# A change to a kernel

A Trainium2 kernel in raw Bass. Each change is traced through the code before it is run; then its result is given, and at the end why.

## The inputs

The reference program's inputs, by name, type and shape:

~~~text
x: float32 [64, 32, 256]
ctx_1024: float32 [64, 257, 256]
mask_BxS2_bf1: bool [64, 257]
L0_xattn_ln_x_g: float32 [256]
L0_xattn_ln_x_b: float32 [256]
L0_xattn_ln_l_g: float32 [256]
L0_xattn_ln_l_b: float32 [256]
L0_xattn_qn_g: float32 [64]
L0_xattn_kn_g: float32 [64]
L0_xattn_Wq: float32 [256, 1024]
L0_xattn_Wkv: float32 [256, 2048]
L0_xattn_Wout: float32 [1024, 256]
L0_xattn_bout: float32 [256]
L0_attn_Wq: float32 [256, 256]
L0_attn_Wk: float32 [256, 256]
L0_attn_Wv: float32 [256, 256]
L0_attn_Wo: float32 [256, 256]
L0_attn_qn_w: float32 [16]
L0_attn_kn_w: float32 [16]
L0_ffn_gate_w: float32 [256, 64]
L0_ffn_shared_gate_w: float32 [256, 1]
L0_ffn_shared_gate_up_w: float32 [256, 1024]
L0_ffn_shared_down_w: float32 [512, 256]
L0_ffn_expert_gate_up_w: float32 [64, 256, 256]
L0_ffn_expert_down_w: float32 [64, 128, 256]
L1_xattn_wq: float32 [256, 16, 64]
L1_xattn_wk: float32 [256, 16, 64]
L1_xattn_wv: float32 [256, 16, 64]
L1_xattn_wo: float32 [16, 64, 256]
L1_xattn_bo: float32 [256]
L1_attn_c_attn_w: float32 [768, 256]
L1_attn_c_attn_b: float32 [768]
L1_attn_q2l_w: float32 [32, 16]
L1_attn_q2l_b: float32 [32]
L1_attn_kv2l_w: float32 [32, 16]
L1_attn_kv2l_b: float32 [32]
L1_attn_l2o_w: float32 [16, 32]
L1_attn_l2o_b: float32 [16]
L1_attn_wqk_w: float32 [32, 32]
L1_attn_wqk_b: float32 [32]
L1_attn_cproj_w: float32 [256, 256]
L1_attn_cproj_b: float32 [256]
L1_ffn_weight: float32 [256, 256]
L1_ffn_aux_weight1: float32 [256, 256]
L1_ffn_aux_weight2: float32 [256, 256]
L1_ffn_bias: float32 [256]
~~~

## The kernel

This version passes the check below. Parts that the changes do not touch are left out, as marked.

~~~python
from collections import namedtuple
from contextlib import ExitStack, contextmanager
import numpy as np
import concourse.bass as bass
from concourse import mybir
F32 = mybir.dt.float32
BF16 = mybir.dt.bfloat16
U32 = mybir.dt.uint32
F32R = mybir.dt.float32r
U8 = mybir.dt.uint8
ALU = mybir.AluOpType
ACT = mybir.ActivationFunctionType
AX = mybir.AxisListType
P = 128
B, S, D = 64, 32, 256
NT = B * S // P
BT = P // S
FC = D // P
H, DH = 16, 64
INNER = H * DH
NP_ = INNER // P
CTX = 257
KF = 2
LEFT = CTX - KF * P
GB = 8
NG = B // GB
GT = GB * S
HC = H // BT
# ... lines 29 to 32 left out
PARTS = 3
# ... lines 34 to 36 left out
class Kit:
    def __init__(self, nc, ctx, dram):
        self.nc, self.dram, self.used = nc, dram, []
        self.all = ctx.enter_context(nc.psum_tensor("banks", [P, 8, 512], F32))
        self.bank = [self.all[:, 2 * i:2 * i + 2, :] for i in range(4)]
        self.X = ctx.enter_context(nc.sbuf_tensor("residual", [P, NT, D], F32))
        self.ident = ctx.enter_context(nc.sbuf_tensor("ident", [P, P], F32))
        self.ident16 = ctx.enter_context(nc.sbuf_tensor("ident16", [P, P], BF16))
# ... lines 45 to 56 left out
    def psum(self, i):
        return self.bank[i // 2][:, i % 2, :]
# ... lines 59 to 72 left out
def row_stats(nc, dve, rows, stats, mean_var, stats_done, aggr_done, base=0):
# ... lines 74 to 82 left out
class Norm:
    def __init__(self, kit, stage, stack):
        self.kit, self.nc = kit, kit.nc
# ... lines 86 to 95 left out
    def root(self, pool, first, count, calls):
        pool.wait_ge(self.s.kept, first + count)
        part = slice(first, first + count)
# ... lines 99 to 101 left out
    def rows(self, out, n, rstd=None):
# ... lines 103 to 115 left out
def past(engine, sem, value):
    if not isinstance(value, int) or value > 0:
        engine.wait_ge(sem, value)
class KeyedFront:
    RB, QB, KEYS = 4, 4, 4
    ROWS = KF * P
    TAIL = S + LEFT
    NK = ROWS + TAIL
    def __init__(self, kit, stack, stage, weights):
        self.kit, self.weights = kit, weights
        ROWS, NK = self.ROWS, self.NK
        self.m = kit.buffers(
            stack, q=([P, self.QB, NP_, S], F32), kT=([P, 2, NP_, NK], F32), mask=([P, 2, NK], BF16), one=([P, P], BF16), tails=([P, 2, D], F32R),
            raw=([P, 2, KF, D], F32), stats=([P, KF, 6], F32), mv=([P, 2, KF, 2], F32), rstd=([P, 2, KF], F32), rows=([P, self.RB, KF, D], F32),
# ... lines 130 to 136 left out
    def raw(self, engine, n, j):
# ... lines 138 to 145 left out
        for at, rows in ((0, d.lat_hi_b[n]), (S, d.lat_lo_b[n]), (2 * S, d.lat_hi_b[n]), (PARTS * S, d.last_parts[n])):
            engine.dma_start(self.m.tails[at:at + rows.shape[0], j % 2, :].bitcast(F32), rows).then_inc(self.stack_in[j % 2], 16)
def keyed_vector(front, dve):
    kit, nc, m, s, wk = front.kit, front.kit.nc, front.m, front.s, front.weights.mk
    RB, KEYS, ROWS, NK = front.RB, front.KEYS, front.ROWS, front.NK
# ... lines 151 to 176 left out
    def keys(n, k, i, banks=key_bank):
# ... lines 178 to 187 left out
def keyed_pool(front, pool):
    kit, nc, m, s, wk = front.kit, front.kit.nc, front.m, front.s, front.weights.mk
    RB, KEYS, ROWS, NK = front.RB, front.KEYS, front.ROWS, front.NK
# ... lines 191 to 206 left out
def keyed_scalar(front, act):
    kit, nc, m, s, wk = front.kit, front.kit.nc, front.m, front.s, front.weights.mk
    RB, KEYS, ROWS, NK = front.RB, front.KEYS, front.ROWS, front.NK
# ... lines 210 to 233 left out
def keyed_tensor(front, pe):
    kit, nc, m, s, wk = front.kit, front.kit.nc, front.m, front.s, front.weights.mk
    RB, KEYS, ROWS, NK = front.RB, front.KEYS, front.ROWS, front.NK
    rows_bank, norm_bank, key_bank, raw_in = front.rows_bank, front.norm_bank, front.key_bank, front.raw_in
    def rows_T(n, b):
        pe.wait_ge(s.rows, (n + 1) * KF)
        past(pe, s.x_lo, n)
        if not isinstance(n, int) or n >= 3:
            pe.wait_ge(s.mix1, n + (-3))
        for f in range(FC):
            for t in range(KF):
                mm = nc.tensor.transpose(rows_bank[:, f * ROWS + t * P:f * ROWS + (t + 1) * P], m.rows[:, b, t, f * P:(f + 1) * P], kit.ident[:])
        mm.then_inc(s.rT_ps, 1)
    def keys(n, k, i, banks=key_bank):
# ... lines 248 to 293 left out
    return named(dict(rows_T=rows_T, keys=keys, key_sums=key_sums, sums_T=sums_T, norms_T=norms_T, spread=spread))
def latent_queries(kit, cross, front, ahead):
    nc, d = kit.nc, kit.dram
    X = kit.X
    XP = 4
# ... lines 299 to 302 left out
    with kit.stage() as st:
        m = kit.buffers(
# ... lines 305 to 309 left out
            qT=([P, 2, BT, NP_, S], F32), kT=([P, 2, BT, NP_, S], F32), last=([B, D], F32), mvl=([B, 1, 2], F32), rl=([B, 1], F32),
# ... lines 311 to 313 left out
        s = kit.sems("lat", "w_in wk_in last_in valid_in half set ident16 stats aggr eps r1 r1sq var2 r2 r gain cent ln_ready hi lo lnT_ps lnT k_ps k_sq k_copied kss "
                     "q_ps q_sq q_copied qss rq_scaled rq rk_scaled rk qh kh qT_ps qT_low qT_high kT_ps kT last_cent passed lastn last_hi last3 lastT_ps lastT kl_ps kl_sq "
                     "kl_copied kl_ss rkl_scaled rkl klh klT_ps klT masked mask_out last_out sel_in high split")
        x_in = kit.several("lat", "x_in", XP)
        ln_stored, qT_stored, kT_stored = kit.pair("lat", "ln_stored"), kit.pair("lat", "qT_stored"), kit.pair("lat", "kT_stored")
        def past(engine, sem, value):
            if not isinstance(value, int) or value > 0:
                engine.wait_ge(sem, value)
        with nc.Block(no_gpsimd_drain=True) as block:
            @block.sync
            def _(sp):
                x_tiles = d.x.rearrange("(t p) d -> p t d", p=P)
                def rows(i):
                    part = slice(i * NT // XP, (i + 1) * NT // XP)
# ... lines 328 to 376 left out
            def _(dve):
# ... lines 378 to 387 left out
                def variances(tiles, count):
                    part = slice(tiles.start, tiles.stop)
# ... lines 390 to 393 left out
                def roots(tiles, count):
                    part = slice(tiles.start, tiles.stop)
# ... lines 396 to 521 left out
            def _(pool):
# ... lines 523 to 527 left out
                def first_roots(tiles, calls):
                    part = slice(tiles.start, tiles.stop)
                    hold(pool, s.aggr, tiles.stop, s.passed)
                    inv_root(nc, pool, kit.neg_half[:, 0:len(tiles)], m.r1[:, part], m.mv[:, part, 1], 1.0, LN_EPS, ALU.add, s.eps, calls + 1, s.r1)
                def second_roots(tiles, calls, count):
                    part = slice(tiles.start, tiles.stop)
# ... lines 534 to 583 left out
            def _(act):
                f = keyed_scalar(front, act)
                def rows_T(n, k):
                    act.wait_ge(s.lnT_ps, n + 1)
                    nc.scalar.copy(m.lnT[:, k].rearrange("p f t -> p (f t)"), kit.psum(0)[:, 0:FC * P]).then_inc(s.lnT, 1)
# ... lines 589 to 610 left out
                def keys_T(n, k, stores):
                    act.wait_ge(kT_stored[k], stores * 16)
                    for i, bank in enumerate((1, 6)):
                        act.wait_ge(s.kT_ps, n * 2 + (i + 1))
                        nc.scalar.copy(m.kT[:, k, :, i * HP:(i + 1) * HP, :], kit.psum(bank).rearrange("p (a b t) -> p b a t", a=HP, b=BT)).then_inc(s.kT, 1)
# ... lines 616 to 673 left out
            def _(pe):
# ... lines 675 to 677 left out
                def rows_T(n, k):
                    pe.wait_ge(s.ln_ready, n + 1)
                    past(pe, s.lnT, n)
                    for f in range(FC):
                        mm = nc.tensor.transpose(kit.psum(0)[:, f * P:(f + 1) * P], m.ln[:, k, f * P:(f + 1) * P], kit.ident[:])
                    mm.then_inc(s.lnT_ps, 1)
                def product(lhsT, rows, bank, w, done):
                    for half in range(2):
                        for f in range(FC):
                            mm = nc.tensor.matmul(kit.psum(bank + half)[0:rows, :], lhsT[:, f, :], w[:, f, half * 512:(half + 1) * 512], start=(f == 0), stop=(f == FC - 1))
                    mm.then_inc(done, 1)
# ... lines 689 to 705 left out
                def keys_T(n, k):
                    pe.wait_ge(s.kh, n + 1)
                    columns(m.key[:, k, 0:HP * P], 1, P, s.kT_ps)
                    pe.wait_ge(s.qT_low, n + 1)
                    columns(m.key[:, k, HP * P:INNER], 6, P, s.kT_ps)
# ... lines 711 to 779 left out
class CrossWeights:
    def __init__(self, kit, stack, stage, keyed):
        self.kit, self.keyed = kit, keyed
        self.m = kit.buffers(stack, wv=([P, FC, INNER], F32), wo=([P, NP_, D], F32), bo=([P, D], F32))
        if keyed:
            self.mk = kit.buffers(stack, wk_hi=([P, FC, INNER], F32R), wk_lo=([P, FC, INNER], F32R), sel=([P, 2, P], BF16),
                                  g_x=([P, D], F32), b_x=([P, D], F32), heads=([P, 2, S], F32))
            self.loaded, self.count = kit.semaphore(f"{stage}_loaded"), 16 * 6
        else:
            self.mp = kit.buffers(stack, wkT=([P, NP_, D], F32))
            self.first, self.first_count = kit.semaphore(f"{stage}_first"), 16 * 2
            self.loaded, self.count = kit.semaphore(f"{stage}_loaded"), 16 * 2
# ... lines 792 to 806 left out
def cross_keyed(kit, stage, weights, front, plain, after):
    nc, d = kit.nc, kit.dram
    X, wm, wk = kit.X, weights.m, weights.mk
    RB, QB, KEYS, ROWS, TAIL, NK = front.RB, front.QB, front.KEYS, front.ROWS, front.TAIL, front.NK
# ... lines 811 to 814 left out
    with kit.stage() as st:
        own = kit.buffers(
            st, oT=([P, NP_, GT], F32), mix=([P, FC, H, GT], F32), r_hi=([P, 2, KF, D], F32R), r_lo=([P, 2, KF, D], F32R),
            score=([P, HC, NK], F32), top=([P, HC], F32), ntop=([P, HC], F32), mass=([P, HC], F32), rmass=([P, HC], F32),
# ... lines 819 to 822 left out
        score, prob_bank, mix_bank = [kit.psum(i) for i in range(HC)], [kit.psum(i) for i in range(KF + 1)], [kit.psum(3), kit.psum(4)]
        out_bank = [kit.psum(4), kit.psum(5)]
        def place(h):
            return BT * (2 * (h // 8) + h % 2) + h // 2 % BT
# ... lines 827 to 832 left out
        with nc.Block(no_gpsimd_drain=True) as block:
# ... lines 834 to 855 left out
            def _(dve):
# ... lines 857 to 873 left out
                def probs_low(n):
# ... lines 875 to 877 left out
                    part = slice(2 * S, PARTS * S + LEFT)
# ... lines 879 to 961 left out
            def _(act):
# ... lines 963 to 974 left out
                def mixed(n, j):
# ... lines 976 to 1008 left out
            def _(pe):
                f = keyed_tensor(front, pe)
                def scores(n, k, j, loads):
# ... lines 1012 to 1036 left out
                def mix(n, k, f, loads):
                    part = slice(f * P, (f + 1) * P)
                    if f == 0:
                        pe.wait_ge(s.r_lo, n + 1)
                        pe.wait_ge(stack_in[k], loads * 64)
                    terms = [(r[:, k, t, part], p[:, t, :], done, n * KF + (t + 1)) for t, r, p, done in (
                        (0, m.r_hi, m.p_hi, s.p_hi), (0, m.r_lo, m.p_hi, None), (1, m.r_hi, m.p_hi, s.p_hi), (1, m.r_lo, m.p_hi, None),
                        (0, m.r_hi, m.p_lo, s.p_lo), (1, m.r_hi, m.p_lo, s.p_lo))]
                    terms.append((m.tails[:, k, part], m.p_tail[:], s.t_lo, n + 1))
                    for at, (lhsT, rhs, done, count) in enumerate(terms):
                        if f == 0 and done is not None:
                            pe.wait_ge(done, count)
                        mm = nc.tensor.matmul(mix_bank[f], lhsT, rhs, start=(at == 0), stop=(at == len(terms) - 1))
                    mm.then_inc(s.mix_ps, 1)
                def project(g, more):
# ... lines 1052 to 1055 left out
                    for i in range(NP_ // 2):
                        if i >= 2:
                            pe.wait_ge(s.o_dve if i % 2 else s.o_act, g * (NP_ // 4) + i // 2)
                        for pr in (2 * i, 2 * i + 1):
                            for half in range(2):
                                h = 2 * pr + half
                                for f in range(FC):
                                    mm = nc.tensor.matmul(key_bank[i % 2][half * DH:(half + 1) * DH, (pr % 2) * GT:(pr % 2 + 1) * GT],
                                                          wm.wv[:, f, h * DH:(h + 1) * DH], m.mix[:, f, place(h), :], start=(f == 0), stop=(f == FC - 1),
                                                          skip_group_check=True)
# ... lines 1066 to 1103 left out
def cross_plain(kit, stage, kept, weights, w_q, norm, turning, after):
    nc, d = kit.nc, kit.dram
    X, wm, wkT = kit.X, weights.m, weights.mp.wkT
    RB, TB = 4, 4
    HALF = HC // 2
    GN = GT // P
    with kit.stage() as st:
        with ExitStack() as before:
            rotary = RotaryProducts(kit, before, turning)
        m = kit.buffers(
            st, mix=([P, FC, H, GT], F32), qT=([P, NP_, GT], F32), qk=([P, FC, GB, H, S], F32),
# ... lines 1115 to 1125 left out
        score, spread = kit.bank[0:2], kit.bank[2]
# ... lines 1127 to 1133 left out
        def past(engine, sem, value):
            if value > 0:
                engine.wait_ge(sem, value)
# ... lines 1137 to 1141 left out
        with nc.Block(no_gpsimd_drain=True) as block:
# ... lines 1143 to 1162 left out
            def _(dve):
# ... lines 1164 to 1190 left out
                def normed(n, h):
                    k, part = n % 2, slice(h * HALF, (h + 1) * HALF)
# ... lines 1193 to 1327 left out
            def _(act):
                def rows_T(u, tiles):
                    act.wait_ge(s.xlT_ps, u + 1)
                    nc.scalar.copy(m.xlT[:, :, span(tiles)], kit.psum(6).rearrange("p (f t) -> p f t", f=FC)[:, :, span(tiles)]).then_inc(s.xlT, 1)
# ... lines 1332 to 1347 left out
                def mixed(n, j):
# ... lines 1349 to 1395 left out
            def _(pe):
                def rows_T(g, tiles, n):
                    pe.wait_ge(s.xl, g * GN + tiles.stop)
                    past(pe, s.mix0, n)
                    if g == 0:
                        past(pe, s.q_act, 2 * tiles.start)
                    for f in range(FC):
                        for i in tiles:
                            mm = nc.tensor.transpose(kit.psum(6)[:, f * GT + i * P:f * GT + (i + 1) * P], m.xl[:, i, f * P:(f + 1) * P], kit.ident[:])
                    mm.then_inc(s.xlT_ps, 1)
# ... lines 1406 to 1417 left out
                def scores(n, h):
                    j = n % GB
                    if h == 0:
                        pe.wait_ge(rowsT_in[n % TB], uses(n, TB) * 16)
                    for c in range(h * HALF, (h + 1) * HALF):
                        past(pe, s.p, (n - 1) * HC + c + 1)
                        for f in range(FC):
                            mm = nc.tensor.matmul(score[h][:, c - h * HALF, 0:CTX], m.qk[:, f, j, c * BT:(c + 1) * BT, :].rearrange("p h q -> p (h q)"),
                                                  m.rowsT[:, n % TB, f, :], start=(f == 0), stop=(f == FC - 1))
                        mm.then_inc(s.s_ps, 1)
# ... lines 1428 to 1435 left out
                def mix(n):
                    k = n % 2
                    pe.wait_ge(s.r_lo, n + 1)
                    past(pe, s.mix0, n)
                    past(pe, s.mix1, n)
                    for f in range(FC):
                        part = slice(f * P, (f + 1) * P)
                        terms = [(w[:, k, t, part], p[:, t, :], done, n * KF + (t + 1)) for t, w, p, done in (
                            (0, m.r_hi, m.p_hi, s.p_hi), (0, m.r_lo, m.p_hi, None), (1, m.r_hi, m.p_hi, s.p_hi), (1, m.r_lo, m.p_hi, None),
                            (0, m.r_hi, m.p_lo, s.p_lo), (1, m.r_hi, m.p_lo, s.p_lo))]
                        for at, (lhsT, rhs, done, count) in enumerate(terms):
                            if f == 0 and done is not None:
                                pe.wait_ge(done, count)
                            mm = nc.tensor.matmul(kit.bank[3][:, f, :], lhsT, rhs, start=(at == 0), stop=(at == len(terms) - 1))
                        mm.then_inc(s.mix_ps, 1)
# ... lines 1451 to 1470 left out
                def project(g):
                    pe.wait_ge(s.mix0, (g + 1) * GB)
                    pe.wait_ge(s.mix1, (g + 1) * GB)
                    for i in range(NP_ // 2):
                        if i >= 2:
                            pe.wait_ge(s.o_dve if i % 2 else s.o_act, g * (NP_ // 4) + i // 2)
                        for pr in (2 * i, 2 * i + 1):
                            for half in range(2):
                                h = 2 * pr + half
                                for f in range(FC):
                                    mm = nc.tensor.matmul(spread[half * DH:(half + 1) * DH, i % 2, (pr % 2) * GT:(pr % 2 + 1) * GT],
                                                          wm.wv[:, f, h * DH:(h + 1) * DH], m.mix[:, f, h, :], start=(f == 0), stop=(f == FC - 1),
                                                          skip_group_check=True)
# ... lines 1484 to 1533 left out
class PlainWeights:
    rotary = False
    def __init__(self, kit, stack):
        self.kit = kit
        self.m = kit.buffers(stack, w=([P, FC, 3 * D], F32), wo=([P, FC, D], F32), gain=([P, 2], F32))
        self.zeroed, self.loaded, self.count = kit.semaphore("plain_zeroed"), kit.semaphore("plain_loaded"), 16 * (4 + 2 * BT)
# ... lines 1540 to 1549 left out
class RotaryWeights:
    rotary = True
    def __init__(self, kit, stack):
        self.kit = kit
# ... lines 1554 to 1556 left out
        self.zeroed, self.loaded, self.count = kit.semaphore("rotary_zeroed"), kit.semaphore("rotary_loaded"), 16 * (5 + 8)
# ... lines 1558 to 1571 left out
        self.kit, self.out = kit, weights
# ... lines 1573 to 1588 left out
        nc, kit, m, s, w = self.kit.nc, self.kit, self.m, self.s, self.out.m.w
# ... lines 1590 to 1601 left out
        nc, kit, s, w = self.kit.nc, self.kit, self.s, self.out.m.w
# ... lines 1603 to 1607 left out
        nc, kit, m, s = self.kit.nc, self.kit, self.m, self.s
# ... lines 1609 to 1638 left out
        nc, kit, m, s = self.kit.nc, self.kit, self.m, self.s
# ... lines 1640 to 1661 left out
def self_attention(kit, stage, weights, norm, ahead, extra, after):
    nc = kit.nc
    X = kit.X
    rotary, wm = weights.rotary, weights.m
    LS = S ** -0.5
    EV = D // H
    VB = 5
    QK = 1024 if rotary else 512
    GN = GT // P
    with kit.stage() as st:
        m = kit.buffers(
            st, xl=([P, 2, D], F32), xlT=([P, 2, FC, P], F32), qk=([P, 2, 2 * H, S], F32), v=([P, VB, H, S], F32), qT=([P, 2, HC, P], F32), kT=([P, 2, HC, P], F32),
            score=([P, H, S], F32), top=([P, H], F32), prob=([P, H, S], F32), mass=([P, H], F32), rmass=([P, H], F32), pT=([P, 2, H, S], F32), yT=([P, FC, P], F32))
        if rotary:
            r = kit.buffers(st, one=([P, P], BF16), causal=([P, HC, S], BF16),
                            lat=([P, 2 * H, S], F32), turn=([P, 2 * H, S], F32), qrT=([P, 512], F32), qb=([P, 1], F32))
# ... lines 1678 to 1684 left out
        score = kit.all[:, 4:8, 0:P].rearrange("p a (c k) -> p a c k", c=HC)
        mixed = kit.all[:, 4:8, P:P + FC * S].rearrange("p b (f q) -> p b f q", f=FC)
        def place(h):
            return h % BT * HC + h // BT
        def past(engine, sem, value):
            if value > 0:
                engine.wait_ge(sem, value)
# ... lines 1692 to 1694 left out
        with nc.Block(no_gpsimd_drain=True) as block:
# ... lines 1696 to 1699 left out
            def _(dve):
# ... lines 1701 to 1708 left out
                def cosines(n):
                    past(dve, s.kT_ps, n - 1)
                    for done, i in ((0, 1), (1, 0)):
                        dve.wait_ge(s.qk_ps, n * 2 + i + 1)
                        if done:
                            dve.wait_ge(s.lat, n * 2 + 1)
                        nc.vector.tensor_tensor(m.qk[:, n % 2, i * H:(i + 1) * H, :].rearrange("p h (i e) -> p h i e", e=2),
                                                kit.psum(2 + i).rearrange("p (h i e) -> p h i e", h=H, e=2),
                                                wm.cos[:].unsqueeze(1).unsqueeze(3).to_broadcast([P, H, 16, 2]), ALU.mult).then_inc(s.cosed, 1)
                def queries_keys(n):
                    if rotary:
                        dve.wait_ge(s.cosed, n * 2 + 2)
                        dve.wait_ge(s.turned, n * 2 + 2)
                        nc.vector.tensor_tensor(m.qk[:, n % 2], m.qk[:, n % 2], r.turn[:], ALU.add).then_inc(s.qk, 1)
                    else:
                        if n < 2:
                            dve.wait_ge(s.zero, (first_qk, all_qk)[n])
                        dve.wait_ge(s.raw, n + 1)
                        dve.wait_ge(s.rss, n + 1)
                        past(dve, s.kT_ps, n - 1)
                        nc.vector.tensor_tensor(m.qk[:, n % 2, :, 0:16], r.raw[:, n % 2].rearrange("p (h e) -> p h e", e=16),
                                                r.rss[:, n % 2].unsqueeze(2).to_broadcast([P, 2 * H, 16]), ALU.mult).then_inc(s.qk, 1)
                def shifted(n):
                    dve.wait_ge(s.s_ps, n + 1)
                    nc.vector.tensor_reduce(m.top[:].rearrange("p (a c) -> p a c", a=BT), score, AX.X, ALU.max).then_inc(s.top, 1)
                    dve.wait_ge(s.top, n + 1)
                    past(dve, s.p, n)
                    nc.vector.tensor_tensor(m.score[:].rearrange("p (a c) k -> p a c k", a=BT), score,
                                            m.top[:].rearrange("p (a c) -> p a c", a=BT).unsqueeze(3).to_broadcast([P, BT, HC, S]), ALU.subtract).then_inc(s.shift, 1)
                def softmax(n):
# ... lines 1739 to 1745 left out
                    past(dve, s.y_ps, n - 1)
                    nc.vector.transpose(m.pT[:, n % 2].rearrange("p h q -> p (h q)"), m.prob[:].rearrange("p h k -> p (h k)")).then_inc(s.pT, 1)
# ... lines 1748 to 1754 left out
                def step(n, has):
                    if n == -4:
                        constants()
                    if has(1):
                        shifted(n + 1)
                    if has(-1):
                        add(n - 1)
                    if has(1):
                        softmax(n + 1)
                    if has(6):
# ... lines 1765 to 1767 left out
                    if has(3):
                        queries_keys(n + 3)
                    if has(4):
# ... lines 1771 to 1777 left out
                def constants():
                    dve.wait_ge(weights.loaded, weights.count)
                    if rotary:
                        nc.vector.tensor_scalar(r.qb[:], wm.wqkb[:], LS, None, ALU.mult).then_inc(s.qb, 1)
                        nc.vector.tensor_copy(r.causal[:], wm.causal[:].unsqueeze(1).to_broadcast([P, HC, S])).then_inc(s.masked, 1)
# ... lines 1783 to 1786 left out
            def _(pool):
                def inner(n):
                    if rotary:
                        pool.wait_ge(s.lat, n * 2 + 2)
                        past(pool, s.qk, n)
                        lat, turn = (x[:].rearrange("p h (i e) -> p h i e", e=2) for x in (r.lat, r.turn))
                        for e in range(2):
                            nc.gpsimd.tensor_tensor(turn[:, :, :, e], lat[:, :, :, 1 - e], wm.sin[:, e, :].unsqueeze(1).to_broadcast([P, 2 * H, 16]), ALU.mult).then_inc(s.turned, 1)
                    else:
                        pool.wait_ge(s.ss, n + 1)
                        past(pool, s.qk, n - 1)
# ... lines 1798 to 1801 left out
                def step(n, has):
                    if rotary and has(2):
                        bias(n + 2)
                    if has(4):
# ... lines 1806 to 1808 left out
                    if has(-2) and n % GN == 1:
# ... lines 1810 to 1815 left out
                if not rotary:
                    nc.gpsimd.memset(m.qk[:, 0], 0.0).then_inc(s.zero, 1)
                nc.gpsimd.memset(m.v[:, 1:VB], 0.0).then_inc(s.zero, 1)
                if not rotary:
                    nc.gpsimd.memset(m.qk[:, 1], 0.0).then_inc(s.zero, 1)
                steps(step)
            @block.scalar
            def _(act):
                def rows_T(n):
                    act.wait_ge(s.xlT_ps, n + 1)
                    past(act, s.qk_ps, (n - 1) * (2 if rotary else 1))
                    nc.scalar.copy(m.xlT[:, n % 2].rearrange("p f t -> p (f t)"), kit.psum(0)[:, 0:D]).then_inc(s.xlT, 1)
                def inner(n):
                    if rotary:
                        past(act, s.turned, n * 2)
                        for i in range(2):
                            act.wait_ge(s.qk_ps, n * 2 + i + 1)
                            if i == 1:
                                act.wait_ge(s.cosed, n * 2 + 1)
                            nc.scalar.copy(r.lat[:, i * H:(i + 1) * H, :], kit.psum(2 + i).rearrange("p (h l) -> p h l", h=H)).then_inc(s.lat, 1)
                    else:
                        act.wait_ge(s.qk_ps, n + 1)
                        past(act, s.ss, n)
                        nc.scalar.activation(r.sq[:], kit.psum(2), ACT.Square).then_inc(s.sq, 1)
                        past(act, s.qk, n - 1)
                        nc.scalar.copy(r.raw[:, n % 2], kit.psum(2)).then_inc(s.raw, 1)
                def values(n):
                    act.wait_ge(s.v_ps, n + 1)
                    if n < 2:
                        act.wait_ge(s.zero, (first_v, all_v)[n])
                    past(act, s.y_ps, n - VB + 1)
                    src = kit.psum(1)[:, D:2 * D].rearrange("p (a i e) -> p a i e", i=2, e=EV)
                    dst = m.v[:, n % VB].rearrange("p (a i) l -> p a i l", i=2)
                    for i in range(2):
                        nc.scalar.copy(dst[:, :, i, i * EV:(i + 1) * EV], src[:, :, i, :]).then_inc(s.v, 1)
                def queries_T(n):
                    act.wait_ge(s.qT_ps, n + 1)
                    if rotary:
                        past(act, s.qrT_ps, n)
                        nc.scalar.copy(r.qrT[:], kit.psum(2)).then_inc(s.qrT, 1)
                    else:
                        act.wait_ge(s.gain, 1)
                        past(act, s.s_ps, n - 1)
                        nc.scalar.activation(m.qT[:, n % 2].rearrange("p c t -> p (c t)"), kit.psum(2), ACT.Identity, scale=r.gain[:]).then_inc(s.qT, 1)
                def keys_T(n):
                    act.wait_ge(s.kT_ps, n + 1)
                    past(act, s.s_ps, n - 1)
                    nc.scalar.copy(m.kT[:, n % 2].rearrange("p c t -> p (c t)"), kit.psum(3)).then_inc(s.kT, 1)
                def latent_T(n):
                    act.wait_ge(s.qrT_ps, n + 1)
                    if n == 0:
                        act.wait_ge(s.qb, 1)
                    past(act, s.s_ps, n - 1)
                    nc.scalar.activation(m.qT[:, n % 2].rearrange("p c t -> p (c t)"), kit.psum(2), ACT.Identity, bias=r.qb[:], scale=LS).then_inc(s.qT, 1)
                def exps(n):
                    act.wait_ge(s.shift, n + 1)
                    past(act, s.pT, n)
                    nc.scalar.activation(m.prob[:].rearrange("p h k -> p (h k)"), m.score[:].rearrange("p h k -> p (h k)"), ACT.Exp).then_inc(s.p, 1)
                def mix_T(n):
                    act.wait_ge(s.y_ps, n + 1)
                    past(act, s.o_ps, n)
                    nc.scalar.copy(m.yT[:].rearrange("p f (b q) -> p b f q", b=BT), mixed).then_inc(s.yT, 1)
# ... lines 1878 to 1896 stand in the diff
                        extra.second_copy(act)
                steps(step)
            @block.tensor
            def _(pe):
                def rows_T(n):
                    pe.wait_ge(s.xl, n + 1)
                    past(pe, s.xlT, n)
                    for f in range(FC):
                        mm = nc.tensor.transpose(kit.psum(0)[:, f * P:(f + 1) * P], m.xl[:, n % 2, f * P:(f + 1) * P], kit.ident[:])
                    mm.then_inc(s.xlT_ps, 1)
                def product(out, n, columns, bias):
                    if rotary:
                        nc.tensor.matmul(out, r.one[:], wm.b[:, columns], start=True, stop=False)
                    for f in range(FC):
                        mm = nc.tensor.matmul(out, m.xlT[:, n % 2, f, :], w[:, f, columns], start=(f == 0 and not rotary), stop=(f == FC - 1))
                    return mm
                def values(n):
                    pe.wait_ge(s.xlT, n + 1)
# ... lines 1915 to 1976 stand in the diff
                    past(pe, s.x_add, n)
                    for f in range(FC):
# ... lines 1979 to 1999 stand in the diff
                        extra.second_product(pe)
                if rotary:
                    pe.wait_ge(s.one, 1)
                pe.wait_ge(weights.loaded, weights.count)
                steps(step)
class MapWeights:
    def __init__(self, kit, stack):
        self.kit = kit
        self.m = kit.buffers(stack, wT=([P, FC, D], F32), a1T=([P, FC, D], F32), a2=([P, FC, D], F32), b=([P, D], F32), a12=([P, FC, D], F32), w=([P, FC, D], F32))
        self.loaded, self.count = kit.semaphore("map_loaded"), 64
        self.a12_ps, self.a12, self.w_ps, self.w = (kit.semaphore(f"map_{n}") for n in ("a12_ps", "a12", "w_ps", "w"))
        self.bank = [kit.psum(6), kit.psum(7)]
    def load(self, engine):
        m, d = self.m, self.kit.dram
        for sb, src in ((m.wT, d.weightT), (m.a1T, d.aux1T), (m.a2, d.aux2)):
            engine.dma_start(sb[:], src.rearrange("(f p) n -> p f n", p=P)).then_inc(self.loaded, 16)
        engine.dma_start(m.b[:], d.map_b.partition_broadcast(P)).then_inc(self.loaded, 16)
    def product(self, lhsT, rhs, bank, done):
        for i in range(FC):
            for f in range(FC):
                mm = self.kit.nc.tensor.matmul(bank[:, i * D:(i + 1) * D], lhsT[:, f, i * P:(i + 1) * P], rhs[:, f, :], start=(f == 0), stop=(f == FC - 1))
        mm.then_inc(done, 1)
    def first_product(self, pe):
        pe.wait_ge(self.loaded, self.count)
        self.product(self.m.a1T, self.m.a2, self.bank[0], self.a12_ps)
    def second_product(self, pe):
        pe.wait_ge(self.a12, 1)
        self.product(self.m.wT, self.m.a12, self.bank[1], self.w_ps)
# ... lines 2028 to 2033 left out
def tanh_map(kit, weights, norm):
# ... lines 2035 to 2037 left out
    with kit.stage() as st:
        wm = weights.m
        m = kit.buffers(st, xl=([P, TB, D], F32), xlT=([P, TB, FC, P], F32), h=([P, TB, D], F32), y=([P, TB, D], F32), out=([P, TB, D], F32))
        s = kit.sems("map", "xl xlT_ps xlT h_ps h y out")
        stored = kit.several("map", "stored", TB)
        def past(engine, sem, value):
            if value > 0:
                engine.wait_ge(sem, value)
        with nc.Block(no_gpsimd_drain=True) as block:
# ... lines 2047 to 2078 left out
            def _(act):
                def rows_T(n):
                    act.wait_ge(s.xlT_ps, n + 1)
                    past(act, s.h_ps, n - TB + 1)
                    nc.scalar.copy(m.xlT[:, n % TB].rearrange("p f t -> p (f t)"), kit.psum(n % TB)[:, 0:D]).then_inc(s.xlT, 1)
# ... lines 2084 to 2092 left out
            def _(pe):
                def rows_T(n):
                    pe.wait_ge(s.xl, n + 1)
                    past(pe, s.xlT, n - TB + 1)
                    for f in range(FC):
                        mm = nc.tensor.transpose(kit.psum(n % TB)[:, f * P:(f + 1) * P], m.xl[:, n % TB, f * P:(f + 1) * P], kit.ident[:])
                    mm.then_inc(s.xlT_ps, 1)
                for n in range(AHEAD):
                    rows_T(n)
                for n in range(NT):
                    pe.wait_ge(s.xlT, n + 1)
                    past(pe, s.h, n - TB + 1)
                    for f in range(FC):
                        mm = nc.tensor.matmul(kit.psum(4 + n % TB)[:, 0:D], m.xlT[:, n % TB, f, :], wm.w[:, f, :], start=(f == 0), stop=(f == FC - 1))
# ... lines 2107 to 2109 left out
E_, TOPK, CAP = 64, 8, 128
# ... lines 2111 to 2114 left out
class MixtureWeights:
    def __init__(self, kit, stack):
        self.kit = kit
        self.m = kit.buffers(stack, wg=([P, FC, E_ + 1], F32), sgu=([P, FC, 2 * IS], F32), sd=([P, IS // P, D], F32), before=([P, P], F32),
                             rank=([P, NT], F32), first=([P, E_], F32), anti=([P, P], F32))
        self.loaded, self.count = kit.semaphore("moe_loaded"), 112
# ... lines 2121 to 2126 left out
class ExpertWeights:
    def __init__(self, kit, stack):
        self.kit = kit
        m = kit.buffers(stack, wgu=([P, E_ // 2, FC, 2 * I_], F32), wd=([I_, E_ // 2, D], F32))
        self.wgu, self.wd = m
        self.loaded, self.count = kit.semaphore("experts_early"), 2 * 16 * (E_ // 2)
    def load_one(self, engine, e, place, loaded):
        d = self.kit.dram
        engine.dma_start(self.wgu[:, place], d.expert_gu[e].rearrange("(f p) n -> p f n", p=P)).then_inc(loaded, 16)
        engine.dma_start(self.wd[:, place, :], d.expert_down[e]).then_inc(loaded, 16)
class RoutedRows:
    def __init__(self, kit, stack):
        self.kit = kit
        self.m = kit.buffers(stack, flat=([P, EB * ROUTED], F32))
        self.rows = self.m.flat[:].rearrange("p (b c) -> p b c", b=EB)
# ... lines 2142 to 2151 left out
def route(kit, weights, norm, kept, early, routed):
# ... lines 2153 to 2155 left out
    HALF = GN // 2
    SN, RT = IS // P, 8
    RING = {use: i for i, use in enumerate(
        [("rows", 0, 0), ("rows", 0, 1), ("rows", 1, 0), ("rows", 1, 1), ("rows", 2, 0), ("rows", 2, 1), ("keys", 0), ("rows", 3, 0), ("rows", 3, 1), ("keys", 1), ("keys", 2), ("keys", 3)])}
    with kit.stage() as st:
        wm = weights.m
        m = kit.buffers(
            st, ones=([P, P], BF16), before=([P, P], BF16), xlT=([P, FC, B * S], F32), logit=([P, NT, E_ + 1], F32), best=([P, NT, TOPK], F32),
            rest=([P, GT_, E_], F32), chosen=([P, NT, E_], BF16), keep=([P, GT_, E_], F32), place=([P, GT_, E_], F32), far=([P, E_], F32), spot=([P, GT_, TOPK], F32),
            key=([P, HALF, GT_, E_], F32), far_key=([P, HALF, GT_, 2, E_], F32), keyT=([P, HALF * GT_ * P], F32), order=([P, CAP], F32), orderT=([CAP, P], F32), token=([CAP, E_], F32),
            mass=([P, NT], F32), sgate=([P, NT], F32), gated=([P, 2, GS], F32), up=([P, 2, GS], F32), hid=([P, 2, SN, GS], F32))
        s = kit.sems("moe", "c_set xl ring_ps ring lg_ps logit best rest chosen place_ps far keep placed place key spot address shift e sgate_e sgate1 sgate weighed mass rmass w "
# ... lines 2168 to 2171 left out
        with nc.Block(no_gpsimd_drain=True) as block:
# ... lines 2173 to 2330 left out
            def _(act):
                def rows_T(g, half):
                    use, n = RING["rows", g, half], GT_ * g + 2 * half
                    act.wait_ge(s.ring_ps, use + 1)
                    nc.scalar.copy(m.xlT[:, :, n * P:(n + 2) * P], kit.psum(use % 2).rearrange("p (f t) -> p f t", f=FC)).then_inc(s.ring, 1)
                def keys_T(g):
                    use, part = RING["keys", g], slice(DH * (g // HALF), DH * (g // HALF) + E_)
                    act.wait_ge(s.ring_ps, use + 1)
                    nc.scalar.copy(m.keyT[part, (g % HALF) * GS:(g % HALF + 1) * GS], kit.psum(use % 2)[part, :]).then_inc(s.ring, 1)
# ... lines 2340 to 2378 left out
            def _(pe):
                def rows_T(g, half):
                    use, n = RING["rows", g, half], GT_ * g + 2 * half
                    pe.wait_ge(s.xl, n + 2)
                    if use >= 2:
                        pe.wait_ge(s.ring, use - 1)
                    for f in range(FC):
                        for i in range(2):
                            mm = nc.tensor.transpose(kit.psum(use % 2)[:, (2 * f + i) * P:(2 * f + i + 1) * P], rows_[:, (n + i) % RT, f * P:(f + 1) * P], kit.ident[:])
                    mm.then_inc(s.ring_ps, 1)
# ... lines 2389 to 2415 left out
                def keys_T(g):
                    use = RING["keys", g]
                    pe.wait_ge(s.key, g + 1)
                    pe.wait_ge(s.ring, use - 1)
                    for i in range(GT_):
                        if g < HALF:
                            mm = nc.tensor.transpose(kit.psum(use % 2)[0:E_, i * P:(i + 1) * P], m.key[:, g, i, :], kit.ident[:])
                        else:
                            mm = nc.tensor.transpose(kit.psum(use % 2)[:, i * P:(i + 1) * P], m.far_key[:, g - HALF, i].rearrange("p h e -> p (h e)"), kit.ident[:])
                    mm.then_inc(s.ring_ps, 1)
# ... lines 2426 to 2498 left out
        rows, rows_in, stored = routed.rows, routed.rows_in, kit.several("exp", "stored", OB)
# ... lines 2500 to 2541 left out
                def rows_T(e):
                    act.wait_ge(s.rT_ps, e + 1)
                    if e >= 2:
                        act.wait_ge(s.gu_ps, e - 1)
                    nc.scalar.copy(m.rowsT[:, e % 2].rearrange("p f t -> p (f t)"), kit.psum(e % 2)[:, 0:FC * CAP]).then_inc(s.rT, 1)
# ... lines 2547 to 2561 left out
                def rows_T(e):
                    pe.wait_ge(rows_in[e % EB], 16 * (e // EB + 1))
                    if e >= 2:
                        pe.wait_ge(s.rT, e - 1)
                    for f in range(FC):
                        mm = nc.tensor.transpose(kit.psum(e % 2)[:, f * CAP:(f + 1) * CAP], rows[:, e % EB, f * P:(f + 1) * P], kit.ident[:])
                    mm.then_inc(s.rT_ps, 1)
# ... lines 2569 to 2595 left out
def build(nc, dram):
    d = dram
    with ExitStack() as ctx:
        kit = Kit(nc, ctx, dram)
        with kit.stage() as outer:
            norms = named({stage: Norm(kit, stage, outer) for stage in ("sa0", "moe", "lq1", "sa1", "map")})
            kept = kit.buffers(outer, token=([CAP, E_], U32), address=([P, NT, TOPK], U32))
            with kit.stage() as st:
# ... lines 2604 to 2610 left out
                mix = MixtureWeights(kit, st)
# ... lines 2612 to 2621 left out
def kernel(**inputs):
# ... lines 2623 to 2658 left out
    for i in ("hi", "lo"):
        lat = nc.dram_tensor(f"scratch_lat_{i}", (B * S, D), F32, kind="Internal").ap()
# ... lines 2661 to 2673 left out
~~~

## The check

Each version is built for the chip and then run in the instruction-level simulator with its race detector on. The run must end, and the outputs must be finite and agree with the reference within bounds. A version can fail by a data race, a semaphore race, a deadlock, NaN or inf, wrong values, a read of memory that it has not written, or a refusal by the build. The simulator fills memory that was never written with NaN and refuses most reads of bytes that still belong to an earlier tile. The race detector takes semaphore waits and drains, with what follows from them, as order. Queue order serves between TensorE's matmuls and transposes, except in the row-tile case below; on another engine it does not order a compute instruction's write after an earlier compute instruction's read, whatever the distance. It also counts as data races, when nothing orders them, two engines on one PSUM bank and 32-partition quadrant, reads included; two matmuls from different row tiles of one tiling mode into one bank and quadrant; and two Pool instructions in which different Q7 cores both read or both write the same 16 partitions, the cores being counted from each operand's start partition. A wait on an engine's compute instruction covers its earlier compute instructions. Most reads of SBUF or PSUM bytes last written under another tensor's name are refused, padding included.

## Change 1, to the kernel above

~~~diff
--- before.py
+++ after.py
@@ -1878,19 +1878,19 @@
                 def step(n, has):
                     if has(2):
                         queries_T(n + 2)
+                    if has(2):
+                        keys_T(n + 2)
                     if has(1):
                         exps(n + 1)
-                    if has(2):
-                        keys_T(n + 2)
                     if has(5):
                         rows_T(n + 5)
-                    if has(0):
-                        mix_T(n)
                     if rotary and has(2):
                         latent_T(n + 2)
                     if has(4):
                         values(n + 4)
                         inner(n + 4)
+                    if has(0):
+                        mix_T(n)
                     if extra is not None and n == -4:
                         extra.first_copy(act)
                     if extra is not None and n == -3:
@@ -1915,62 +1915,68 @@
                     past(pe, s.x_add, n - 4)
                     past(pe, s.v, n * 2)
                     product(kit.psum(1)[:, D:2 * D], n, slice(QK, QK + D), rotary).then_inc(s.v_ps, 1)
-                def project(n):
-                    pe.wait_ge(s.xlT, n + 1)
-                    past(pe, s.qT, n - 1)
-                    past(pe, s.kT, n - 1)
-                    if rotary:
-                        past(pe, s.lat, n * 2)
-                        past(pe, s.cosed, n * 2)
-                    else:
-                        past(pe, s.raw, n)
-                    for i in range(QK // 512):
-                        product(kit.psum(2 + i), n, slice(i * 512, (i + 1) * 512), rotary).then_inc(s.qk_ps, 1)
-                def queries_keys_T(n, more):
-                    pe.wait_ge(s.qk, n + 1)
-                    if more:
+                def project(n, i):
+                    if i == 0:
+                        pe.wait_ge(s.xlT, n + 1)
+                        past(pe, s.qT, n - 1)
+                        past(pe, s.kT, n - 1)
                         if rotary:
-                            pe.wait_ge(s.lat, n * 2 + 4)
-                            pe.wait_ge(s.cosed, n * 2 + 4)
+                            past(pe, s.lat, n * 2)
+                            past(pe, s.cosed, n * 2)
                         else:
-                            pe.wait_ge(s.raw, n + 2)
-                    for i, done in enumerate((s.qT_ps, s.kT_ps)):
-                        for c in range(HC):
-                            mm = nc.tensor.transpose(kit.psum(2 + i)[:, c * P:(c + 1) * P], m.qk[:, n % 2, (i * HC + c) * BT:(i * HC + c + 1) * BT, :].rearrange("p h l -> p (h l)"), kit.ident[:])
-                        mm.then_inc(done, 1)
+                            past(pe, s.raw, n)
+                    product(kit.psum(2 + i), n, slice(i * 512, (i + 1) * 512), rotary).then_inc(s.qk_ps, 1)
+                def queries_keys_T(n, part, more):
+                    if part == 0:
+                        pe.wait_ge(s.qk, n + 1)
+                        if more:
+                            if rotary:
+                                pe.wait_ge(s.lat, n * 2 + 4)
+                                pe.wait_ge(s.cosed, n * 2 + 4)
+                            else:
+                                pe.wait_ge(s.raw, n + 2)
+                    i = part // 2
+                    for c in (part % 2 * 2, part % 2 * 2 + 1):
+                        mm = nc.tensor.transpose(kit.psum(2 + i)[:, c * P:(c + 1) * P], m.qk[:, n % 2, (i * HC + c) * BT:(i * HC + c + 1) * BT, :].rearrange("p h l -> p (h l)"), kit.ident[:])
+                    if part % 2 == 1:
+                        mm.then_inc((s.qT_ps, s.kT_ps)[i], 1)
                 def latent_T(n):
                     pe.wait_ge(s.qrT, n + 1)
                     nc.tensor.matmul(kit.psum(2), wm.wqk[:], r.qrT[:], start=True, stop=True).then_inc(s.qrT_ps, 1)
-                def scores(n):
-                    if n == 0 and extra is not None:
-                        pe.wait_ge(extra.w, 1)
-                    pe.wait_ge(s.qT, n + 1)
-                    pe.wait_ge(s.kT, n + 1)
-                    past(pe, s.yT, n - 1)
-                    if rotary:
-                        if n == 0:
-                            pe.wait_ge(s.masked, 1)
+                def scores(n, eighth):
+                    if eighth == 0:
+                        if n == 0 and extra is not None:
+                            pe.wait_ge(extra.w, 1)
+                        pe.wait_ge(s.qT, n + 1)
+                        pe.wait_ge(s.kT, n + 1)
+                        past(pe, s.shift, n)
+                        past(pe, s.yT, n - 1)
+                        if rotary:
+                            if n == 0:
+                                pe.wait_ge(s.masked, 1)
+                            for a in range(BT):
+                                nc.tensor.matmul(kit.all[:, 4 + a, 0:P], kit.ident16[:], r.causal[:].rearrange("p c k -> p (c k)"), start=True, stop=False, skip_group_check=True)
+                    c = eighth // 2
+                    for b in (eighth % 2 * 2, eighth % 2 * 2 + 1):
                         for a in range(BT):
-                            nc.tensor.matmul(kit.all[:, 4 + a, 0:P], kit.ident16[:], r.causal[:].rearrange("p c k -> p (c k)"), start=True, stop=False, skip_group_check=True)
-                    for c in range(HC):
+                            rows, tokens = slice(a * S, (a + 1) * S), slice(b * S, (b + 1) * S)
+                            mm = nc.tensor.matmul(score[tokens, a, c, :], m.qT[rows, n % 2, c, tokens], m.kT[rows, n % 2, c, tokens],
+                                                  start=not rotary, stop=True, skip_group_check=True)
+                    if eighth == 7:
+                        mm.then_inc(s.s_ps, 1)
+                def mix(n, eighth, more):
+                    if eighth == 0:
+                        pe.wait_ge(s.pT, n + 1)
+                        if more:
+                            pe.wait_ge(s.shift, n + 2)
+                    f, i = eighth // 4, eighth // 2 % 2
+                    for a in (eighth % 2 * 2, eighth % 2 * 2 + 1):
                         for b in range(BT):
-                            for a in range(BT):
-                                rows, tokens = slice(a * S, (a + 1) * S), slice(b * S, (b + 1) * S)
-                                mm = nc.tensor.matmul(score[tokens, a, c, :], m.qT[rows, n % 2, c, tokens], m.kT[rows, n % 2, c, tokens],
-                                                      start=not rotary, stop=True, skip_group_check=True)
-                    mm.then_inc(s.s_ps, 1)
-                def mix(n, more):
-                    pe.wait_ge(s.pT, n + 1)
-                    if more:
-                        pe.wait_ge(s.shift, n + 2)
-                    for f in range(FC):
-                        for i in range(2):
-                            for a in range(BT):
-                                for b in range(BT):
-                                    rows, part, h = slice(b * S, (b + 1) * S), slice(a * S, (a + 1) * S), f * 2 * BT + 2 * a + i
-                                    mm = nc.tensor.matmul(mixed[part, b, f, :], m.v[rows, n % VB, h, :], m.pT[rows, n % 2, place(h), :],
-                                                          start=(i == 0), stop=(i == 1), skip_group_check=True)
-                    mm.then_inc(s.y_ps, 1)
+                            rows, part, h = slice(b * S, (b + 1) * S), slice(a * S, (a + 1) * S), f * 2 * BT + 2 * a + i
+                            mm = nc.tensor.matmul(mixed[part, b, f, :], m.v[rows, n % VB, h, :], m.pT[rows, n % 2, place(h), :],
+                                                  start=(i == 0), stop=(i == 1), skip_group_check=True)
+                    if eighth == 7:
+                        mm.then_inc(s.y_ps, 1)
                 def output(n):
                     pe.wait_ge(s.yT, n + 1)
                     pe.wait_ge(s.v, min(n + 5, NT) * 2)
@@ -1979,21 +1985,24 @@
                         mm = nc.tensor.matmul(kit.psum(1)[:, 0:D], m.yT[:, f, :], wm.wo[:, f, :], start=(f == 0), stop=(f == FC - 1))
                     mm.then_inc(s.o_ps, 1)
                 def step(n, has):
-                    if has(1):
-                        scores(n + 1)
-                    if has(2):
-                        queries_keys_T(n + 2, has(3))
-                    if has(5):
-                        rows_T(n + 5)
+                    for e in range(8):
+                        if has(1):
+                            scores(n + 1, e)
+                        if e == 0 and has(5):
+                            rows_T(n + 5)
+                        if e >= 4 and has(2):
+                            queries_keys_T(n + 2, e - 4, has(3))
                     if has(-1):
                         output(n - 1)
-                    if has(0):
-                        mix(n, has(1))
-                    if rotary and has(2):
-                        latent_T(n + 2)
-                    if has(4):
-                        values(n + 4)
-                        project(n + 4)
+                    for e in range(8):
+                        if has(0):
+                            mix(n, e, has(1))
+                        if rotary and e == 1 and has(2):
+                            latent_T(n + 2)
+                        if e == 3 and has(4):
+                            values(n + 4)
+                        if e in (4, 5) and has(4) and e - 4 < QK // 512:
+                            project(n + 4, e - 4)
                     if extra is not None and n == -4:
                         extra.first_product(pe)
                     if extra is not None and n == -3:
~~~

### Trace

1. The hunks in the diff's order, all in `self_attention`.
 - ACT `step`: `keys_T(n + 2)` moves ahead of `exps(n + 1)`, and `mix_T(n)` moves behind `latent_T`, `values` and `inner`. Touched: banks 2, 3, 1, 4-7; `s.kT`, `s.p`, `s.yT`.
 - PE `project(n, i)`: one half per call, with the waits under `i == 0`. Banks 2 and 3.
 - PE `queries_keys_T(n, part, more)`: four parts of two transposes each. Banks 2 and 3; `s.qT_ps`, `s.kT_ps`.
 - PE `scores(n, eighth)`: eight parts, plus a new `past(pe, s.shift, n)`. Banks 4-7, columns 0:128.
 - PE `mix(n, eighth, more)`: eight parts. Banks 4-7, columns 128:192.
 - PE `step`: scores interleave with `rows_T` and `queries_keys_T`; mix interleaves with `latent_T`, `values` and `project`.

2. Do the parts cover the old loops, with each increment on the last instruction?
 - `HC` = 16 // 4 = 4. Scores: `c = eighth // 2`, with b in (0,1) or (2,3). Eighth 0 is c 0, b 0-1; eighth 3 is c 1, b 2-3; eighth 7 is c 3, b 2-3. That is 8 × 2 × 4 = 64 matmuls in the old order c, b, a, and `s.s_ps` rises once.
 - Mix: eighth 0 is f 0, i 0, a 0-1; eighth 3 is f 0, i 1, a 2-3; eighth 7 is f 1, i 1, a 2-3. This is the old order f, i, a, b, with one `s.y_ps`.
 - Transposes: parts 0 and 1 give c 0-1 and 2-3 of bank 2, with `s.qT_ps` at part 1. Parts 2 and 3 do bank 3, with `s.kT_ps` at part 3.
 - `project`: `QK // 512` is 2 for rotary (e 4, 5) and 1 otherwise (e 4). The counts are unchanged.

3. Can the interleaving break an accumulation? Rotary scores use `start=not rotary`, so they add onto the causal matmul of eighth 0. Between eighths, `rows_T` writes bank 0 and `queries_keys_T` banks 2 and 3. The Trainium skill's PSUM page limits the clearing of bits by a first matmul to its own bank and quadrants, so banks 4-7 keep theirs. In mix, the i 0 start for f 1 comes after f 0's i 1 in each bank and quadrant. The insertions go to banks 2, 1, 2, 3. Each `product` group ends within its own call.

4. Do row tiles meet in a bank? `score[tokens, a, c, :]` uses rows a, hence row tile a, in bank 4+a. `mixed[part, b, f, :]` uses row tile b in bank 4+b. In these two, row tile r only ever meets bank 4+r. The inserted matmuls and transposes go to other banks.

5. Are banks 4-7 safe now that `mix_T` is later?
 - `scores(n+1)` waits `s.yT` ≥ n, so `mix_T(n-1)` has read. It also waits `s.shift` ≥ n+1, so DVE has read `scores(n)`.
 - `mix(n)` waits `s.shift` ≥ n+2 before writing beside `scores(n+1)`.
 - DVE `shifted(n+1)` starts on `s_ps` ≥ n+2, which follows PE's wait on `yT` ≥ n, so it cannot meet ACT's `mix_T(n-1)`. `mix_T(n)` follows `y_ps` ≥ n+1, which follows `shift` ≥ n+2.
 - Last trip with a mix, n = 15: `scores` is absent, but `output(14)` waits `yT` ≥ 15 before `mix(15)`. The tail is closed.

6. Is bank 1 safe with `values` in the middle of mix? `output(n-1)` waits `v` for `min(n+4, NT) * 2`, so ACT has read `values(n+3)`. `values(n+4)` waits `x_add` ≥ n, so DVE has read the output columns. Both waits remain, in the same order.

7. Are banks 2 and 3 safe?
 - `queries_keys_T(n+2)` part 0 waits `lat` and `cosed` ≥ 2n+8 (or `raw` ≥ n+4), which covers the readers of `project(n+3)`. In the plain version bank 3's reader is `keys_T(n+1)`, covered by `kT` ≥ n+2 in `scores(n+1)`, eighth 0.
 - `latent_T(n+2)` waits `qrT` ≥ n+3, after ACT's read of bank 2.
 - `project(n+4, 0)` waits `qT` and `kT` ≥ n+3 and the lat/cosed counts. Call i 1 is behind it on the same queue, so its missing waits are inherited.

8. Do SBUF slots depend on the old order?
 - `values(n+4)` on ACT writes `v` slot (n+4) % 5, which `mix(n-1)` read. It waits `y_ps` ≥ n.
 - `mix(0)` needs `values(0)`: `values(3)` in step -1 waited `v` ≥ 6. `mix(1)` follows `output(0)`, which waits `v` ≥ 10.
 - `yT` has one buffer: `mix_T(n)` waits `o_ps` ≥ n.
 - `keys_T(n+2)` waits `s_ps` ≥ n+1 for its slot. `exps` keeps its waits on `shift` and `pT`.
 - DVE rewrites `m.top` after `s_ps`, and PE reaches that increment only past the new `shift` wait, which covers the earlier read.

9. Is there a wait cycle? In ACT step n:
 - `queries_T` and `keys_T` need parts 1 and 3 of `queries_keys_T(n+2)`. Those need `qk` ≥ n+3 from DVE step n-1 and `lat` 2n+8 from `inner(n+3)`, ACT step n-1. Neither needs `exps(n+1)`.
 - `exps` needs `shifted(n+1)`, hence scores eighth 7.
 - `mix_T(n)` needs mix eighth 7, which now stands behind PE's `latent_T(n+2)`, `values(n+4)` and `project(n+4)`. These need `qrT`, `qT` and `kT` ≥ n+3, `xlT` ≥ n+5 and the lat counts. ACT issues all of them before `mix_T(n)`, and `latent_T` on ACT needs PE's e 1 only.
 - ACT `values` and `inner(n+4)` need PE e 3 to 5. Rotary `inner` also needs `cosed`, from DVE `cosines(n+4)`, which needs both halves of `project` and then `lat`. ACT copies the first half before it waits `cosed`, so that handshake completes.
 - `add(n-1)` on DVE needs `output(n-1)`, which needs `yT` ≥ n from ACT step n-1. No cycle follows.

10. Does `rows_T(n+5)`, now before scores eighth 7, create one? It waits `xl` ≥ n+6 and `xlT` ≥ n+5. If `xl(n+5)` were written after `shifted(n+1)`, PE would block itself. DVE prints `if has(6):` in a place that fits production one step earlier, so `xl(n+5)` would belong to step n-1, behind `shifted(n)` only. The body (lines 1765 to 1767) is left out; the printed lines show no cycle.

11. Start and `extra`: in step -4 no scores or mix run, so the `e` loops issue only `values(0)` and `project(0)`. Map products in banks 6 and 7 precede `scores(0)`, which still waits `extra.w`. `first_copy` stays after the ACT work of that step, and PE's product needs nothing later.

12. Weighing: all part counts match and every reader of a shared bank still has its wait. The riskiest new order is `mix_T(n)` behind `values` and `inner` while mix is split around `project`. `past(pe, s.yT, n - 1)` in `scores` closes its bank reuse, and step 9 its progress. The remaining doubt is the unseen production of `xl`. The forecast is a pass.

Verdict before the run: it passes the check (chance of passing: 89 in 100).

### Result

The version passed the check. It also gave the right result on a Trainium2 chip.

## Why change 1 passed

A near version failed with a data race:

~~~text
PsumBankConflict: PSUM bank conflict (core 0): PE WRITE(banks) and the earlier DVE READ(banks) both use PSUM bank 4, partitions 0-31, and nothing orders them: the earlier instruction is DVE instruction #2386 and engine PE is only synchronized with DVE instructions through #2377.
Prior Instruction I-23047 : DVE TensorTensor wait:S[sa0_top]>=1 out=[dt.float32@score_22981_set:[[512, 128], [1, 512]]] in=[dt.float32@banks_set+2048:[[4096, 128], [512, 4], [1, 128]], dt.float32@top_22982_set:[[16, 128], [1, 16], [0, 32]]] op=AluOpType.subtract  update:S[sa0_shift]++1
[cut]
~~~

From that version to this one:

~~~diff
--- before.py
+++ after.py
@@ -1950,4 +1950,5 @@
                         pe.wait_ge(s.qT, n + 1)
                         pe.wait_ge(s.kT, n + 1)
+                        past(pe, s.shift, n)
                         past(pe, s.yT, n - 1)
                         if rotary:
~~~

The fragile place is the second tile's first write into the score banks. `scores(1)` refills banks 4-7 while DVE's `shifted(0)` may still be reading them.

Before the change, ACT issued `exps(n + 1)` ahead of `keys_T(n + 2)`. In step -1, `exps(0)` waited `s.shift` ≥ 1 before `keys_T(1)` raised `s.kT` to 2. The PE wait `pe.wait_ge(s.kT, n + 1)` in `scores(1)` therefore covered DVE's read through ACT. The change puts `keys_T` first, and that cover is gone.

From `scores(2)` on, `mix(n - 2)` has already waited `s.shift` ≥ n. Before `scores(1)` no mix has run, and `past(pe, s.yT, n - 1)` has value 0 and waits for nothing.

The added `past(pe, s.shift, n)` restores the order: `scores(1)` waits `s.shift` ≥ 1.

The near version lacks only that line. Its message names the DVE subtract on `banks` with `S[sa0_top]>=1`, which is `shifted(0)`, read in bank 4, and a PE write that nothing orders; PE was synchronized only through #2377, the read is #2386. The message does not name the PE instruction; likely it is `scores(1)`.

The rule comes from the message and the check: two engines on one PSUM bank and quadrant need an order, reads included. The Trainium skill's PSUM page gives the collision as a hardware error. The near version on a chip: not run.

The trace in hindsight. The forecast was right. Step 5 decided it: `scores(n+1)` waits `s.shift` ≥ n+1, "so DVE has read `scores(n)`". It did not say why the line is newly needed: `keys_T` no longer follows `exps`, and only `scores(1)` lacks another cover. Step 12 ranked the late `mix_T(n)` as riskiest; the near version's run broke at the score read instead.

Step 11 is false: in step -4 "the `e` loops issue only `values(0)` and `project(0)`". With `has(5)` they also issue `rows_T(1)`, since -4 + 5 = 1.

Step 10 rested on left-out lines for the writer of `xl`; the passing run settles that no deadlock follows there. Its "behind `shifted(n)` only" is too short: in the printed DVE `step`, `add(n-2)` and `softmax(n)` of step n-1 also stand before `if has(6):`.

To carry over. When an instruction is moved ahead of another on its queue, check which waits of the other its semaphore carried to third engines, and test the first trips, where the steady-state waits are absent or have value 0.
